# Tail of the PE schedule in the GNN kernel: order inside the output projection, and extra PE work before the last aggregation

A Trainium2 kernel in raw Bass, reviewed for correctness before it was run.

## The reference

~~~python
import numpy as np
import jax
import jax.numpy as jnp
def _softmax(x, axis=-1):
    return jax.nn.softmax(x, axis=axis)
def _gelu(x):
    return jax.nn.gelu(x, approximate=True)
def _silu(x):
    return jax.nn.silu(x)
def _sigmoid(x):
    return jax.nn.sigmoid(x)
def _layernorm(x, axis=-1, eps=1e-05):
    m = jnp.mean(x, axis=axis, keepdims=True)
    v = jnp.var(x, axis=axis, keepdims=True)
    return (x - m) / jnp.sqrt(v + eps)
def _scatter_add(tgt, idx, src, axis=0):
    return tgt.at[idx].add(src)
def _segment_sum(src, seg, n):
    return jax.ops.segment_sum(src, seg, n)
kernel_name = 'mk_gnn_preln_d1_gnn_r8_42dbf4'
def setup_inputs(seed: int=0):
    np.random.seed(seed)
    _w = jnp.asarray
    def _rec_inputs():
        import jax
        import jax.numpy as jnp
        _gk = jax.random.key(seed)
        x = -0.0003713 + 1 * jax.random.normal(jax.random.fold_in(_gk, 1), (12500, 128), jnp.float32)
        src = jax.random.randint(jax.random.fold_in(_gk, 2), (200000,), 0, 12500, jnp.int32)
        dst = jax.random.randint(jax.random.fold_in(_gk, 3), (200000,), 0, 12500, jnp.int32)
        _o = jnp.argsort(dst, stable=True)
        src = src[_o]
        dst = dst[_o]
        edge_weight = jax.random.uniform(jax.random.fold_in(_gk, 12), (200000,), jnp.float32, 0.0, 0.999999)
        return (x, src, dst, edge_weight)
    x, src, dst, edge_weight = _rec_inputs()
    def _L0_gnn_setup():
        import jax
        import jax.numpy as jnp
        import numpy as np
        N = 12500
        D = 128
        M = 200000
        TOPK = 16
        DECAY_LAMBDA = 1.0
        key = jax.random.key(seed)
        ks = jax.random.split(key, 7)
        scale = 1.0 / np.sqrt(D)
        return {'node_feats': jax.random.normal(ks[0], (N, D), jnp.float32), 'edge_index': jax.random.randint(ks[1], (2, M), 0, N, dtype=jnp.int64), 'edge_dt': jax.random.uniform(ks[2], (M,), jnp.float32), 'W_self': jax.random.normal(ks[3], (D, D), jnp.float32) * scale, 'W_msg': jax.random.normal(ks[4], (D, D), jnp.float32) * scale, 'W_Q': jax.random.normal(ks[5], (D, D), jnp.float32) * scale, 'W_K': jax.random.normal(ks[6], (D, D), jnp.float32) * scale}
    _L0_gnn_all = _L0_gnn_setup()
    _L0_gnn_in = {k: v for k, v in _L0_gnn_all.items() if k in ('W_self', 'W_msg', 'W_Q', 'W_K')}
    del _L0_gnn_all
    return {'x': x, 'src': src, 'dst': dst, 'edge_weight': edge_weight, 'L0_gnn_W_self': _L0_gnn_in['W_self'], 'L0_gnn_W_msg': _L0_gnn_in['W_msg'], 'L0_gnn_W_Q': _L0_gnn_in['W_Q'], 'L0_gnn_W_K': _L0_gnn_in['W_K']}
def reference(x, src, dst, edge_weight, L0_gnn_W_self, L0_gnn_W_msg, L0_gnn_W_Q, L0_gnn_W_K):
    import jax
    import jax.numpy as jnp
    def _L0_gnn_ref(node_feats, edge_index, edge_dt, W_self, W_msg, W_Q, W_K):
        import jax
        import jax.numpy as jnp
        import numpy as np
        N = 12500
        D = 128
        M = 200000
        TOPK = 16
        DECAY_LAMBDA = 1.0
        n, d = node_feats.shape
        src, dst = (edge_index[0], edge_index[1])
        Qv = node_feats @ W_Q.T
        Ku = node_feats @ W_K.T
        score = jnp.einsum('md,md->m', Qv[dst], Ku[src]) * (1.0 / np.sqrt(d))
        score = score * jnp.exp(-DECAY_LAMBDA * edge_dt)
        order = jnp.lexsort((-score, dst))
        dst_s = dst[order]
        src_s = src[order]
        score_s = score[order]
        seg_start = jnp.searchsorted(dst_s, dst_s, side='left')
        rank = jnp.arange(dst_s.shape[0]) - seg_start
        keep = rank < TOPK
        neg_inf = jnp.float32(-jnp.inf)
        score_m = jnp.where(keep, score_s, neg_inf)
        seg_max = jax.ops.segment_max(score_m, dst_s, num_segments=n, indices_are_sorted=True)
        w = jnp.where(keep, jnp.exp(score_m - seg_max[dst_s]), 0.0)
        denom = jax.ops.segment_sum(w, dst_s, num_segments=n, indices_are_sorted=True)
        alpha = w / jnp.where(denom[dst_s] > 0, denom[dst_s], 1.0)
        msgs = node_feats[src_s] @ W_msg.T
        agg = jax.ops.segment_sum(alpha[:, None] * msgs, dst_s, num_segments=n, indices_are_sorted=True)
        return jax.nn.relu(node_feats @ W_self.T + agg)
    edge_index = jnp.stack([src, dst])
    h = jnp.maximum(_layernorm(x, axis=-1), 0.0)
    x = x + _L0_gnn_ref(h, edge_index, edge_weight, L0_gnn_W_self, L0_gnn_W_msg, L0_gnn_W_Q, L0_gnn_W_K)
    return x
_drawn_inputs = setup_inputs
def setup_inputs(seed=0):
    import zlib
    import numpy as np
    out = dict(_drawn_inputs(seed))
    spreads = {}
    factors = {}
    for name, (base, spread) in spreads.items():
        noise = np.random.default_rng([zlib.crc32(name.encode()), seed]).standard_normal(out[name].shape)
        drawn = base * np.exp(spread * noise) if base else spread * noise
        out[name] = jnp.asarray(drawn.astype(out[name].dtype))
    for name, factor in factors.items():
        out[name] = (out[name] * factor).astype(out[name].dtype)
    return out
~~~

## The kernel before

This version passed the check below.

Parts that the change does not touch are left out, as marked.

~~~python
import itertools
import concourse.bass as bass
from concourse import mybir
from contextlib import ExitStack
class Line:
    def __init__(self, sem, names, last=None, final=None):
        self.sem, self.names = sem, names
        self.last, self.final = last, final
        self.done = 0
    def order(self, b):
        return self.final if self.last is not None and b == self.last else self.names
    def mark(self, ins, b, name):
        at = b * len(self.names) + self.order(b).index(name)
        assert at == self.done, (b, name, self.done)
        self.done += 1
        ins.then_inc(self.sem, 1)
    def at(self, b, name):
        return b * len(self.names) + self.order(b).index(name) + 1
    def wait(self, eng, b, name):
        if b >= 0:
            eng.wait_ge(self.sem, self.at(b, name))
def gnn_kernel(nc, x, src, dst, ew, w_self, w_msg, w_q, w_k, out):
    f32, i32, bf16, i16 = mybir.dt.float32, mybir.dt.int32, mybir.dt.bfloat16, mybir.dt.int16
    ALU, ACT, AX = mybir.AluOpType, mybir.ActivationFunctionType, mybir.AxisListType
    N, D, M = 12500, 128, 200000
    NB, B = 125, 100
    T, TP, SLOT = 18, 18, 48
    DW = 3 * SLOT + 2
    CAP = T * 128
    RUN = 1600
    NR = M // RUN
    MP = M + CAP
    ROWS = 98
    SCALE = 1.0 / D ** 0.5
    NEG = -3.0e38
    TAKEN = -3.4e38
    LEAST = -2.0e38
    TINY = 1.0e-30
    EPS = 1e-5
    GG = [4, 4, 4, 2, 4]
    GQ = [4, 4, 4, 4, 2]
    OC = [0, 6, 12, 18]
    RED = [8, 10]
    GP = [5, 5, 4, 4]
    SURE = 16
    AHEAD = 8
    CH = [16, 16, 16, 16, 16, 18]
    NCH = len(CH)
    C0 = [sum(CH[:c]) for c in range(NCH + 1)]
    RAW = 4
    NE = 7
    NI = 6
    LEAD_AT = 79
    LEAD_THEN = 71
    LEAD_LESS = 34
    NM = 3
    PIECE = 4
    LEAD = 5
    CP = [1, 1, 1, 1, 3, 9]
    H = nc.dram_tensor("H_table", [N, D], f32, kind="Internal").ap()
    D16 = nc.dram_tensor("D16_table", [1, MP], i16, kind="Internal").ap()
    META = nc.dram_tensor("META_table", [4, MP], f32, kind="Internal").ap()
    ctx = ExitStack()
    with ctx:
        def sb(name, shape, dt=f32):
            return ctx.enter_context(nc.sbuf_tensor(name, shape, dt))
        def pb(name):
            return ctx.enter_context(nc.psum_tensor(name, [128, 512], f32))
        def sem(name):
            return ctx.enter_context(nc.semaphore(name))
# ... lines 71 to 74 left out
        boffp = sb("boffp", [128, B])
        identb = sb("identb", [128, 128], bf16)
        thr = sb("thr", [128, 1])
        ones = sb("ones", [128, 1])
        wts = sb("wts", [128, 4, 128])
        A = sb("A", [128, 128])
        WsT = sb("WsT", [128, 128])
        WmT = sb("WmT", [128, 128])
        zc = sb("zc", [128, 1])
        epsc = sb("epsc", [128, 1])
        X = sb("X", [128, ROWS, 128])
# ... lines 86 to 98 left out
        Z = sb("Z", [128, 2 * T * 128])
# ... lines 100 to 118 left out
        MR = [sb(f"MR{q}", [128, 128]) for q in range(NM)]
# ... lines 120 to 123 left out
        xb = [sb(f"xb{q}", [128, 128]) for q in range(2)]
        hT = [sb(f"hT{q}", [128, 128]) for q in range(5)]
        G3 = [sb(f"G3{q}", [128, 3, 128], bf16) for q in range(2)]
        Gr = sb("Gr", [128, 128])
        Et = [sb(f"E{q}", [128, T * 128]) for q in range(2)] + [Z[:, 0:T * 128], Z[:, T * 128:2 * T * 128]] + [
            X[:, a:a + T, :].rearrange("p t d -> p (t d)") for a in (26 - T, 26, 26 + T)]
        P = X[:, 26 + 2 * T:26 + 3 * T, :].rearrange("p t d -> p (t d)")
        junk = X[:, 26 + 3 * T:26 + 4 * T, :].rearrange("p t d -> p (t d)")
        OT = [sb(f"OT{q}", [128, T, 128], bf16) for q in range(3)]
        O = [sb(f"O{q}", [128, T * 128], bf16) for q in range(3)]
# ... lines 134 to 138 left out
        XL = X[0:NR, 73:98, :].rearrange("p r d -> p (r d)")
# ... lines 140 to 154 left out
        DEG = sb("DEG", [128, B])
        CNT = sb("CNT", [128, B])
# ... lines 157 to 166 left out
        V = sb("V", [128, 3])
# ... lines 168 to 179 left out
        FM = sb("FM", [128, 4])
# ... lines 181 to 184 left out
        FE, FOT, FO, GF, DG, FW, FP, UA, EQ, KP, CU = (X[:, k, :] for k in range(11))
        C1, C2 = X[:, 12:14, :].rearrange("p a b -> p (a b)"), X[:, 14:16, :].rearrange("p a b -> p (a b)")
        FC = 16 + 128
# ... lines 188 to 190 left out
        pB, pC = pBC[:, 0:128], pBC[:, 128:256]
        pG = [pb(f"pG{g}") for g in range(3)]
        pS = pb("pS")
        pHM, pL = pS[:, 160:160 + TP], pS[:, 192:192 + TP]
        pU = pb("pU")
        pO = pU[:, 128:256]
        pT = pb("pT")
        def gx(g):
            return pG[g][:, :] if g < 3 else pS[:, 256:512] if g == 3 else pT[:, :]
        s_x = [sem(f"s_x{c}") for c in range(NCH)]
        s_w = sem("s_w")
# ... lines 202 to 226 left out
        SEL = ["deg", "pen", "Shm", "Sl", "Sm", "m8a", "top", "mr1", "m8b", "thr", "cnt", "rec", "Vh", "Vr", "Vm", "Vl"]
        VM = Line(sem("VM"), [f"s{g}" for g in range(5)] + ["r0", "r1", "sd", "sh", "sr", "sm", "sl", "sw", "D"], last=B - 1,
                  final=["s0", "s1", "s2", "r0", "s3", "s4", "r1", "sd", "sh", "sr", "sm", "sl", "sw", "D"])
        VW = Line(sem("VW"), SEL + ["we", "dx", "ge", "gr", "w"])
        VF = Line(sem("VF"), ["fin"])
        VA = Line(sem("VA"), ["idx", "dec", "D01"])
        VB = Line(sem("VB"), ["Gr", "Gl"])
        VO = Line(sem("VO"), ["O0", "O1", "O2"])
        PG = Line(sem("PG"), ["Gx0", "Gx1", "Gx2", "Gx3"])
        PX = Line(sem("PX"), ["Gx4"])
        PT = Line(sem("PT"), [f"T{g}" for g in range(5)])
        PM = Line(sem("PM"), ["agg0", "agg1", "agg2", "agg3", "out"])
        PS_ = Line(sem("PSc"), ["Sc"])
        PW = Line(sem("PW"), ["Wx"])
        PA = Line(sem("PA"), ["mT"])
        PB = Line(sem("PB"), ["hT", "G"])
        LP = Line(sem("LP"), ["P2", "P3"])
        AC = Line(sem("AC"), ["cp"])
        AX_ = Line(sem("AX"), ["den"])
        AE = Line(sem("AE"), ["ed"])
        AT = Line(sem("AT"), [f"T{g}" for g in range(5)])
        AU = Line(sem("AU"), ["U"])
        AM = Line(sem("AM"), ["P0", "P1", "P2", "P3"])
        AB = Line(sem("AB"), ["hT", "Gh", "Gm"])
# ... lines 251 to 267 left out
        shares = ["rstd", "nmr", "n", "h"]
        vn = ["zero", "ident", "identb", "mr0", "msf", "pad16", "pad", "rawd", "neq", "val", "scan", "c1", "winr", "win", "wini",
              "ctmp", "carry", "slot"]
        vn += [f"{k}0" for k in moments] + ["cnt2", "rb", "rbrow", "rbf", "al", "alf", "step", "cp"] + [f"{k}0" for k in shares]
# ... lines 272 to 276 left out
        VS = Once(s_v, vn)
# ... lines 278 to 280 left out
        AS = Once(s_a, an + ["A", "WsT", "WmT", f"h{NCH - 1}", "zero2"] + [f"{k}{b}" for b in range(RAW) for k in ("rsqrt", "raw")])
        PS = Once(s_p, ["src0", "smp", "last", "rb", "A", "WsT", "WmT"])
        IO = Once(s_io, ["iota", "pidx", "boff", "boffp", "thr", "eid", "cmask"])
# ... lines 284 to 292 left out
        RUNS = [(0, 112), (112, NR)]
        R_ = slice(0, NB)
# ... lines 295 to 298 left out
        def fetch(e, v):
            for k in (0, 1, 3):
                last = e.dma_start(FM[:, k:k + 1], META[k, bass.ds(v["e0"], 128)].rearrange("(p a) -> p a", a=1),
                                   allow_slow_non_contiguous=True).then_inc(s_fl, 16)
            return last
        SCORES = [
# ... lines 305 to 312 left out
            step("ACT", lambda e, v: e.activation(FO[R_, :], pA[R_, 0:128], ACT.Copy)),
            step("PE", lambda e, v: e.matmul(pB[:, 0:128], lhsT=FO[R_, :], rhs=GF[R_, :], start=True, stop=True)),
            step("DVE", lambda e, v: e.tensor_tensor_reduce(out=DG, in0=FE, in1=pB[:, 0:128], scale=1.0, scalar=0.0,
                                                            op0=ALU.mult, op1=ALU.add, accum_out=fs[:, 0:1])),
            step("DVE", lambda e, v: e.tensor_tensor(fs[:, 1:2], fs[:, 0:1], FM[:, 3:4], ALU.mult)),
            step("DVE", lambda e, v: e.tensor_scalar(DG, ident[:, :], fs[:, 1:2], None, ALU.mult)),
            step("PE", lambda e, v: e.matmul(pS[R_, 0:128], lhsT=FOT[:, R_], rhs=DG, start=True, stop=True)),
            step("DVE", lambda e, v: e.tensor_scalar(EQ[R_, :], FO[R_, :], 1.0, -NEG, ALU.subtract, ALU.mult)),
            step("DVE", lambda e, v: e.tensor_tensor(C1[R_, 16:FC], pS[R_, 0:128], EQ[R_, :], ALU.add)),
        ]
        BEST = [
# ... lines 324 to 328 left out
        MIX = [
# ... lines 330 to 338 left out
            step("ACT", lambda e, v: e.activation(FP[:, R_], pB[:, R_], ACT.Copy)),
            step("PE", lambda e, v: e.matmul(pU[:, R_], lhsT=FE, rhs=FP[:, R_], start=True, stop=True)),
            step("DVE", lambda e, v: e.tensor_tensor(UA[:, R_], UA[:, R_], pU[:, R_], ALU.add)),
        ]
        HEAVY = [
            step("SP", lambda e, v: (e.dma_start(hb[0][R_, :], H[bass.ds(v["b"] * NB, NB), :]).then_inc(s_fl, 16),
                                     e.dma_start(xb[0][R_, :], x[bass.ds(v["b"] * NB, NB), :]).then_inc(s_fl, 16)), 2),
            step("DVE", lambda e, v: (e.memset(UA, 0.0), e.memset(C1[:, 0:16], NEG), e.memset(tie[:, 0:1], 0.0),
                                      e.tensor_copy(bcol[:, :], boff[:, bass.ds(v["b"], 1)]))[-1]),
            step("PE", lambda e, v: e.transpose(pB[:, R_], hb[0][R_, :], ident[R_, R_])),
            step("ACT", lambda e, v: e.activation(hT[0][:, R_], pB[:, R_], ACT.Copy)),
            step("PE", lambda e, v: e.matmul(pA[R_, 0:128], lhsT=hT[0][:, R_], rhs=A[:, :], start=True, stop=True)),
            step("ACT", lambda e, v: e.activation(GF[R_, :], pA[R_, 0:128], ACT.Copy)),
            repeat("edges", SCORES + BEST),
# ... lines 353 to 358 left out
            repeat("edges", SCORES + MIX),
            step("PE", lambda e, v: (e.matmul(pO[R_, :], lhsT=hT[0][:, R_], rhs=WsT[:, :], start=True, stop=False),
                                     e.matmul(pO[R_, :], lhsT=UA[:, R_], rhs=WmT[:, :], start=False, stop=True))[-1]),
            step("DVE", lambda e, v: e.scalar_tensor_tensor(ob[0][R_, :], pO[R_, :], 0.0, xb[0][R_, :], ALU.max, ALU.add)),
            step("SP", lambda e, v: e.dma_start(out[bass.ds(v["b"] * NB, NB), :], ob[0][R_, :]).then_inc(s_fl, 16), 1),
        ]
        FLAGS = [
# ... lines 366 to 374 left out
            step("DVE", lambda e, v: e.scalar_tensor_tensor(hot[R_, :], DEG[R_, :], float(SLOT), hot[R_, :], ALU.is_gt, ALU.max)),
            step("PE", lambda e, v: e.matmul(pS[0:1, 0:B], lhsT=ones[R_, :], rhs=hot[R_, :], start=True, stop=True)),
            step("DVE", lambda e, v: e.scalar_tensor_tensor(hrow[:, 0:B], pS[0:1, 0:B], 0.0, hrow[:, 2 * B:3 * B], ALU.is_gt, ALU.max)),
            step("DVE", lambda e, v: (e.tensor_copy(hint[:, 0:B], hrow[:, 0:B]),
# ... lines 379 to 381 left out
        CLOSE = [step("SP", None)]
# ... lines 383 to 442 left out
        def _(eng):
            eng.dma_start(ms[:, :], src[0:T * 128].rearrange("(t e) -> t e", e=128)).then_inc(s_ms, 16)
            for p, q in RUNS:
                eng.dma_start(rawi[p:q, 1:], dst2[p:q, :]).then_inc(s_dst, 16)
            eng.dma_start(rawi[1:NR, 0:1], dst2[0:NR - 1, RUN - 1:RUN], allow_slow_non_contiguous=True).then_inc(s_dst, 16)
            def pieces(c):
                return [(0, 112, r, min(r + PIECE, C0[c + 1])) for r in range(C0[c], C0[c + 1], PIECE)] + [(112, 127, C0[c], C0[c + 1])]
# ... lines 450 to 471 left out
            def load_h(b):
                q = b % 2
                PB.wait(eng, b - 2, "hT")
                eng.dma_start(hb[q][0:NB, :], H[b * NB:(b + 1) * NB, :]).then_inc(s_hb[q], 16)
            def load_x(b):
                q = b % 2
                VF.wait(eng, b - 2, "fin")
                eng.dma_start(xb[q][0:NB, :], x[b * NB:(b + 1) * NB, :]).then_inc(s_xb[q], 16)
            def store(b):
                VF.wait(eng, b, "fin")
                eng.dma_start(out[b * NB:(b + 1) * NB, :], ob[b % 2][0:NB, :]).then_inc(s_st[b % 2], 16)
            VS.wait(eng, "cp")
            eng.wait_ge(s_mt, 112)
# ... lines 485 to 541 left out
        def _(eng):
            small = dict(allow_small_or_imprecise_dtypes=True)
            IO.mark(eng.iota(iota[:, :], pattern=[[1, 128]], base=0, channel_multiplier=0, **small), "iota")
            IO.mark(eng.iota(pidx[:, :], pattern=[[0, 1]], base=0, channel_multiplier=1, **small), "pidx")
            IO.mark(eng.iota(boff[:, :], pattern=[[NB, B]], base=0, channel_multiplier=0, **small), "boff")
            IO.mark(eng.iota(boffp[:, :], pattern=[[NB, B]], base=0, channel_multiplier=1, **small), "boffp")
            IO.mark(eng.iota(thr[:, :], pattern=[[0, 1]], base=0, channel_multiplier=NB, **small), "thr")
            IO.mark(eng.iota(eid, pattern=[[1, RUN]], base=0, channel_multiplier=RUN, **small), "eid")
            IO.mark(eng.iota(cmask[:, :], pattern=[[-1, NR]], base=0, channel_multiplier=1, **small), "cmask")
# ... lines 551 to 636 left out
        def _(eng):
# ... lines 638 to 646 left out
            VS.mark(eng.tensor_scalar(ident[:, :], iota[:, :], pidx[:, 0:1], None, ALU.is_equal), "ident")
            VS.mark(eng.tensor_scalar(identb[:, :], iota[:, :], pidx[:, 0:1], None, ALU.is_equal), "identb")
            for q in range(NM):
                last = eng.memset(MR[q][:, :], 0.0)
# ... lines 651 to 667 left out
            PS.wait(eng, "smp")
            VS.mark(eng.tensor_scalar(wjunk[:, 0:NR], pG[0][:, 0:NR], thr[:, 0:1], 0.0, ALU.is_lt, ALU.add,
                                      accum_out=cnt1[:, :]), "c1")
            VS.wait(eng, "c1")
# ... lines 672 to 675 left out
            PS.wait(eng, "last")
            VS.mark(eng.scalar_tensor_tensor(ctmp[:, :], cmask[:, :], 0.0, pG[1][0:NR, 0:NR], ALU.is_gt, ALU.mult), "ctmp")
            VS.wait(eng, "ctmp")
            VS.mark(eng.tensor_reduce(carry[:, :], ctmp[:, :], AX.X, ALU.min), "carry")
# ... lines 680 to 714 left out
            R = slice(0, NB)
# ... lines 716 to 790 left out
            def finish(b):
# ... lines 792 to 794 left out
                if b >= 2:
                    eng.wait_ge(s_st[q], 16 * (b // 2))
                yield VF.mark(eng.scalar_tensor_tensor(ob[q][R, :], pO[R, :], 0.0, xb[q][R, :], ALU.max, ALU.add), b, "fin")
            def scores(b):
                if b < RAW:
# ... lines 800 to 908 left out
            def last_rows():
# ... lines 910 to 912 left out
                eng.wait_ge(s_st[q], 16 * ((B - 1) // 2))
                eng.scalar_tensor_tensor(ob[q][R, :], pO[R, :], 0.0, xb[q][R, :], ALU.max, ALU.add).then_inc(VF.sem, 1)
            for b in range(B + 1):
                picks = some(b - 1, choose)
# ... lines 917 to 941 left out
                if b == B:
                    c = b - 1
                    VW.wait(eng, c, "w")
                    for g in (2, 3):
                        for t in range(p0[g], p0[g] + GP[g]):
                            last = eng.tensor_scalar(weighted(c)[:, t * 128:t * 128 + NB], OT[c % 3][:, t, 0:NB], w[:, t:t + 1], None, ALU.mult)
                        LP.mark(last, 0, f"P{g}")
                    walk(FLAGS[6:])
# ... lines 950 to 958 left out
        def _(eng):
            def put(row, tile):
                for p, q in RUNS:
                    eng.dma_start(META[row, 0:M].rearrange("(p r) -> p r", r=RUN)[p:q, :], tile[p:q, :]).then_inc(s_mt, 16)
            VS.wait(eng, "mr0")
            eng.activation(ex[:, 0:1], zc[:, :], ACT.Exp)
            eng.wait_ge(s_src, 32)
            AS.mark(eng.activation(srcf, srci, ACT.Copy), "srcf")
            AS.wait(eng, "srcf")
            put(0, srcf)
            VS.wait(eng, "rawd")
            AS.mark(eng.activation(dst16[:, :], rawd[:, 1:], ACT.Copy), "d16")
            AS.wait(eng, "d16")
            eng.wait_ge(s_ew, 32)
            AS.mark(eng.activation(dec, ewt[:, :], ACT.Exp, bias=zc[0:NR, :], scale=-1.0), "dec")
            AS.wait(eng, "dec")
            put(3, dec)
            VS.wait(eng, "pad")
            eng.dma_start(META[0:4, M:MP], pad[:, :]).then_inc(s_mt, 16)
            eng.dma_start(D16[0:1, M:MP], pad16[:, :]).then_inc(s_md, 16)
            VS.wait(eng, "slot")
            put(2, stt[:, :])
            for p, q in RUNS:
                eng.dma_start(D16[0, 0:M].rearrange("(p r) -> p r", r=RUN)[p:q, :], dst16[p:q, :]).then_inc(s_md, 16)
            def root(c):
                a, z = C0[c], C0[c + 1]
                VS.wait(eng, f"var{c}")
                AS.mark(eng.activation(rstd[:, a:z], var[:, a:z], ACT.Sqrt, bias=epsc[:, :], scale=1.0 / D), f"sq{c}")
            def apply(c):
                VS.wait(eng, f"nmr{c}")
                for r in range(C0[c] + CP[c], C0[c + 1]):
                    last = eng.activation(X[:, r, :], X[:, r, :], ACT.Relu, bias=nmr[:, r:r + 1], scale=rstd[:, r:r + 1])
                AS.mark(last, f"h{c}")
            def clear(buffers, name):
                for q in buffers:
                    last = eng.activation(Et[q][:, 16 * 128:], zc[:, 0:1].to_broadcast([128, (T - 16) * 128]), ACT.Copy)
                AS.mark(last, name)
            root(0)
            apply(0)
            eng.wait_ge(s_mt, 112)
            VS.wait(eng, "cnt2")
            clear((2, 3), "zero1")
            root(1)
            root(2)
            apply(1)
            for c in range(3, NCH):
                root(c)
                apply(c - 1)
            PS.wait(eng, "WmT")
            AS.mark(eng.activation(A[:, :], pB, ACT.Copy, scale=SCALE), "A")
            AS.mark(eng.activation(WsT[:, :], pG[2][:, 0:128], ACT.Copy), "WsT")
            AS.mark(eng.activation(WmT[:, :], pT[:, 0:128], ACT.Copy), "WmT")
            apply(NCH - 1)
            eng.wait_ge(s_ht, 16 * nht)
            clear((4, 5, 6), "zero2")
            def raw_root(b):
                f = 1 if b else 0
                VS.wait(eng, f"rvar{b}")
                AS.mark(eng.activation(rrstd[:, b, f:], rvar[:, b, f:], ACT.Sqrt, bias=epsc[:, :], scale=1.0 / D), f"rsqrt{b}")
            def raw_apply(b):
                f = 1 if b else 0
                VS.wait(eng, f"rnmr{b}")
                for t in range(f, T):
                    rows = Et[b][:, t * 128:(t + 1) * 128]
                    last = eng.activation(rows, rows, ACT.Relu, bias=rnmr[:, b, t:t + 1], scale=rrstd[:, b, t:t + 1])
                AS.mark(last, f"raw{b}")
            def turn(b):
                PM.wait(eng, b - 5, "out")
                eng.wait_ge(PB.sem, PB.at(b, "hT"))
                AB.mark(eng.activation(hT[b % 5][:, 0:NB], pC[:, 0:NB], ACT.Copy), b, "hT")
            def split(b):
                q = b % 2
                eng.wait_ge(PB.sem, PB.at(b, "G"))
                PG.wait(eng, b - 2, "Gx3")
                PX.wait(eng, b - 2, "Gx4")
                AB.mark(eng.activation(G3[q][0:NB, 0, :], pB[0:NB, :], ACT.Copy), b, "Gh")
            def split_rest(b):
                VB.wait(eng, b, "Gr")
                AB.mark(eng.activation(G3[b % 2][0:NB, 1, :], Gr[0:NB, :], ACT.Copy), b, "Gm")
            def turned_nodes(b, g):
                eng.wait_ge(PT.sem, PT.at(b, f"T{g}"))
                AT.mark(eng.activation(OT[b % 3][:, q0[g]:q0[g] + GQ[g], :].rearrange("p t n -> p (t n)"),
                                       pT[:, 0:GQ[g] * 128], ACT.Copy), b, f"T{g}")
            def share(b):
                for t in range(SURE - AHEAD, SURE):
                    landed(eng, b - 1, t)
                eng.wait_ge(s_er, b)
                PM.wait(eng, b - NE, "agg3")
                at = eng.value_load(cprow[0:1, b:b + 1], min_val=0, max_val=(T - 1) * 128)
                AC.mark(eng.activation(Et[b % NE][:, 0:128], Et[(b - 1) % NE][:, bass.ds(at, 128)], ACT.Copy), b - 1, "cp")
            VS.wait(eng, "cp")
            def mixed(b):
                PM.wait(eng, b, "agg3")
                AU.mark(eng.activation(Us[:, 0:NB], pU[:, 0:NB], ACT.Copy), b, "U")
            def best(b):
                eng.wait_ge(VW.sem, VW.at(b, "m8b"))
                AX_.mark(eng.activation(ex[0:NB, 0:16], v8[0:NB, :], ACT.Exp, bias=V[0:NB, 0:1], accum_out=den[0:NB, :]), b, "den")
            def above(b):
                eng.wait_ge(VW.sem, VW.at(b, "dx"))
                AE.mark(eng.activation(ed[:, :], dx[:, :], ACT.Exp), b, "ed")
            def shares_of(c, g):
                for t in range(p0[g], p0[g] + GP[g]):
                    last = eng.activation(weighted(c)[:, t * 128:t * 128 + NB], OT[c % 3][:, t, 0:NB], ACT.Copy, scale=w[:, t:t + 1])
                AM.mark(last, c, f"P{g}")
            raw_root(0)
            turn(0)
            split(0)
            split_rest(0)
            turn(1)
            raw_apply(0)
            split(1)
            raw_root(1)
            split_rest(1)
            for g in range(5):
                turned_nodes(0, g)
            AS.wait(eng, "raw0")
            share(1)
            raw_apply(1)
            AS.wait(eng, "raw1")
            share(2)
            for b in range(B + 2):
                c = b - 1
                if 0 <= b - 2 < B:
                    mixed(b - 2)
                if b + 2 < B:
                    turn(b + 2)
                if b + 1 < B:
                    turned_nodes(b + 1, 0)
                if b + 2 < B:
                    split(b + 2)
                if 3 <= b + 1 < B:
                    share(b + 1)
                if b + 1 < B:
                    turned_nodes(b + 1, 1)
                    turned_nodes(b + 1, 2)
                if 0 <= c < B:
                    best(c)
                if b + 1 < B:
                    turned_nodes(b + 1, 3)
                    turned_nodes(b + 1, 4)
                if b + 2 < B:
                    split_rest(b + 2)
                if 0 <= c < B:
                    above(c)
                    VW.wait(eng, c, "w")
                    if c < B - 1:
                        PM.wait(eng, c - 1, "agg3")
                for g in range(4):
                    if 0 <= c < B and (c < B - 1 or g < 2):
                        shares_of(c, g)
                if b + 2 in range(2, RAW):
                    raw_root(b + 2)
                    raw_apply(b + 2)
                    AS.wait(eng, f"raw{b + 2}")
            walk, general = relay(eng, "ACT")
            walk(FLAGS)
            general()
        @block.tensor
        def _(eng):
            VS.wait(eng, "msf")
            VS.wait(eng, "ident")
            PS.mark(eng.transpose(pA[:, 0:T], msf[:, :], ident[0:T, 0:T]), "src0")
            VS.wait(eng, "rawd")
            PS.mark(eng.matmul(pG[0][:, 0:NR], lhsT=rawd[:, 1:2].to_broadcast([NR, 128]), rhs=ident[0:NR, 0:NR],
                               start=True, stop=True), "smp")
            VS.wait(eng, "scan")
            PS.mark(eng.matmul(pG[1][0:NR, 0:NR], lhsT=stt[:, RUN - 1:RUN].to_broadcast([NR, NR]),
                               rhs=ident[0:NR, 0:NR], start=True, stop=True), "last")
            VS.wait(eng, "rb")
            PS.mark(eng.matmul(pU[0:1, 0:128], lhsT=rb[:, 0:1], rhs=ident[:, :], start=True, stop=True), "rb")
            def prep_a(b):
                q = b % NM
                eng.wait_ge(s_mr[q], 48 * (b // NM + 1))
                VA.wait(eng, b - 1, "D01")
                PA.mark(eng.transpose(pA, MR[q][:, :], ident[:, :]), b, "mT")
            def turn(b):
                q = b % 2
                eng.wait_ge(s_hb[q], 16 * (b // 2 + 1))
                VB.wait(eng, b - 1, "Gr")
                PB.mark(eng.transpose(pC[:, 0:NB], hb[q][0:NB, :], ident[0:NB, 0:NB]), b, "hT")
            def project(b):
                AB.wait(eng, b, "hT")
                PB.mark(eng.matmul(pB[0:NB, :], lhsT=hT[b % 5][:, 0:NB], rhs=A[:, :], start=True, stop=True), b, "G")
            def expand(b, g):
                for k in range(GG[g]):
                    t = g0[g] + k
                    for i in range(3):
                        last = eng.matmul(gx(g)[:, k * 128:(k + 1) * 128], lhsT=O[b % 3][0:NB, t * 128:(t + 1) * 128],
                                          rhs=G3[b % 2][0:NB, i, :], start=(i == 0), stop=(i == 2))
                return last
            def turn_nodes(b, g):
                if g == 0:
                    VM.wait(eng, b - 1, "s4")
                else:
                    AT.wait(eng, b, f"T{g - 1}")
                for k in range(GQ[g]):
                    t = q0[g] + k
                    last = eng.matmul(pT[:, k * 128:(k + 1) * 128], lhsT=O[b % 3][0:NB, t * 128:(t + 1) * 128],
                                      rhs=identb[0:NB, :], start=True, stop=True)
                PT.mark(last, b, f"T{g}")
            def output(d):
                AU.wait(eng, d, "U")
                eng.matmul(pO[0:NB, :], lhsT=hT[d % 5][:, 0:NB], rhs=WsT[:, :], start=True, stop=False)
                PM.mark(eng.matmul(pO[0:NB, :], lhsT=Us[:, 0:NB], rhs=WmT[:, :], start=False, stop=True), d, "out")
            def gather_weights(b):
                VW.wait(eng, b, "Vl")
                VW.wait(eng, b - 1, "we")
                for t in range(T):
                    last = eng.matmul(pW[:, t, :, :].rearrange("p i v -> p (i v)"), lhsT=O[b % 3][0:NB, t * 128:(t + 1) * 128],
                                      rhs=V3[0:NB, :, :].rearrange("p i v -> p (i v)"), start=True, stop=True)
                PW.mark(last, b, "Wx")
            def aggregate(d, places=(0, 1, 2, 3)):
                VF.wait(eng, d - 1, "fin")
                for k in places:
                    g = k if d < B - 1 else (2, 0, 3, 1)[k]
                    if d < B - 1 or g < 2:
                        AM.wait(eng, d, f"P{g}")
                    else:
                        LP.wait(eng, 0, f"P{g}")
                    for t in range(p0[g], p0[g] + GP[g]):
                        last = eng.matmul(pU[:, 0:NB], lhsT=Et[d % NE][:, t * 128:(t + 1) * 128], rhs=weighted(d)[:, t * 128:t * 128 + NB],
                                          start=(k == 0 and t == p0[g]), stop=(k == 3 and t == p0[g] + GP[g] - 1))
                    PM.mark(last, d, f"agg{k}")
            def scatter_scores(b):
                VM.wait(eng, b, "D")
                for t in range(T):
                    last = eng.matmul(pS[:, 0:3 * SLOT + 1], lhsT=OT[b % 3][:, t, :], rhs=Dm[:, t, 0:3 * SLOT + 1], start=(t == 0), stop=(t == T - 1))
                PS_.mark(last, b, "Sc")
            VA.wait(eng, 0, "idx")
            for b in range(LEAD):
                prep_a(b)
            eng.wait_ge(s_w, 64)
            PS.mark(eng.matmul(pB, lhsT=wts[:, 0, :], rhs=wts[:, 1, :], start=True, stop=True), "A")
            PS.mark(eng.transpose(pG[2][:, 0:128], wts[:, 2, :], ident[:, :]), "WsT")
            PS.mark(eng.transpose(pT[:, 0:128], wts[:, 3, :], ident[:, :]), "WmT")
            AS.wait(eng, "WmT")
            VS.wait(eng, "rbf")
            for b in range(2):
                turn(b)
                project(b)
            VO.wait(eng, 0, "O2")
            VB.wait(eng, 0, "Gl")
            for g in range(4):
                PG.mark(expand(0, g), 0, f"Gx{g}")
            for g in range(5):
                turn_nodes(0, g)
            AT.wait(eng, 0, "T4")
            PX.mark(expand(0, 4), 0, "Gx4")
            prep_a(5)
            walk, general = relay(eng, "PE")
            for b in range(B + 2):
                c, d = b - 1, b - 2
                if b + 2 < B:
                    turn(b + 2)
                if b + 1 < B:
                    VO.wait(eng, b + 1, "O2")
                    turn_nodes(b + 1, 0)
                    VB.wait(eng, b + 1, "Gl")
                    PG.mark(expand(b + 1, 0), b + 1, "Gx0")
                if b + 2 < B:
                    project(b + 2)
                if b + 1 < B:
                    turn_nodes(b + 1, 1)
                    PG.mark(expand(b + 1, 1), b + 1, "Gx1")
                if d >= 0:
                    output(d)
                if b + 1 < B:
                    turn_nodes(b + 1, 2)
                    PG.mark(expand(b + 1, 2), b + 1, "Gx2")
                    turn_nodes(b + 1, 3)
                if 0 <= c < B:
                    gather_weights(c)
                if b == B - 1:
                    aggregate(c, (0, 1, 2))
                if b + 1 < B:
                    turn_nodes(b + 1, 4)
                if b < B:
                    VM.wait(eng, b, "D")
                    if b + 1 < B:
                        PG.mark(expand(b + 1, 3), b + 1, "Gx3")
                    scatter_scores(b)
                if b == B - 1:
                    aggregate(c, (3,))
                if b + LEAD + 1 < B:
                    VW.wait(eng, c, "we")
                    prep_a(b + LEAD + 1)
                if b + 1 < B:
                    AT.wait(eng, b + 1, "T4")
                    PX.mark(expand(b + 1, 4), b + 1, "Gx4")
                if b == B:
                    walk(FLAGS)
                if 0 <= c < B and b != B - 1:
                    aggregate(c)
            general()
_INS = ["x", "src", "dst", "edge_weight", "L0_gnn_W_self", "L0_gnn_W_msg", "L0_gnn_W_Q", "L0_gnn_W_K"]
def kernel(**inputs):
    import numpy as _np
    import concourse.bacc as _bacc
    from concourse import mybir as _mybir
    from concourse.bass_utils import run_bass_kernel_spmd as _run
    nc = _bacc.Bacc("TRN2", target_bir_lowering=False, num_devices=1)
    arrays, args = {}, []
    for name in _INS:
        a = _np.ascontiguousarray(inputs[name])
        arrays[f"in_{name}"] = a
        args.append(nc.dram_tensor(f"in_{name}", a.shape, _mybir.dt.from_np(a.dtype), kind="ExternalInput").ap())
    args.append(nc.dram_tensor("out_0", (12500, 128), _mybir.dt.float32, kind="ExternalOutput").ap())
    gnn_kernel(nc, *args)
    r = _run(nc, [arrays], core_ids=[0])
    return _np.asarray(r.results[0]["out_0"])
~~~

## The change

The output projection of a block is a two-matmul group in `pO`: node features times `WsT`, then the aggregated messages times `WmT`. Only the second needs `Us`, so the first is issued ahead of the wait for ACT's copy and fills time in which PE would stand idle. In trip `b == B`, five bf16 matmuls into the spare bank `pG[0]` keep the PE array busy while the last weights are formed, so that the final aggregation runs at the full clock. Results and semaphore counts are meant to stay as they were.

~~~diff
--- before.py
+++ after.py
@@ -1156,10 +1156,10 @@
                     last = eng.matmul(pT[:, k * 128:(k + 1) * 128], lhsT=O[b % 3][0:NB, t * 128:(t + 1) * 128],
                                       rhs=identb[0:NB, :], start=True, stop=True)
                 PT.mark(last, b, f"T{g}")
             def output(d):
+                eng.matmul(pO[0:NB, :], lhsT=hT[d % 5][:, 0:NB], rhs=WsT[:, :], start=True, stop=False)
                 AU.wait(eng, d, "U")
-                eng.matmul(pO[0:NB, :], lhsT=hT[d % 5][:, 0:NB], rhs=WsT[:, :], start=True, stop=False)
                 PM.mark(eng.matmul(pO[0:NB, :], lhsT=Us[:, 0:NB], rhs=WmT[:, :], start=False, stop=True), d, "out")
             def gather_weights(b):
                 VW.wait(eng, b, "Vl")
                 VW.wait(eng, b - 1, "we")
@@ -1246,8 +1246,11 @@
                     AT.wait(eng, b + 1, "T4")
                     PX.mark(expand(b + 1, 4), b + 1, "Gx4")
                 if b == B:
                     walk(FLAGS)
+                    for k in range(5):
+                        eng.matmul(pG[0][:, :], lhsT=identb[:, :], rhs=OT[c % 3][:, 4 * (k % 4):4 * (k % 4) + 4, :].rearrange("p t n -> p (t n)"),
+                                   start=True, stop=True)
                 if 0 <= c < B and b != B - 1:
                     aggregate(c)
             general()
 _INS = ["x", "src", "dst", "edge_weight", "L0_gnn_W_self", "L0_gnn_W_msg", "L0_gnn_W_Q", "L0_gnn_W_K"]
~~~

## The check

The check is the build for the chip, then a run in the instruction-level simulator with its race detector on. The run must end, and the outputs must be finite and agree with the reference within bounds. The ways it can end:

A. it passes
B. a data race: two accesses to the same memory (SBUF, PSUM or DRAM) that nothing orders, a PSUM bank conflict among them
C. a semaphore race: a wait that different increments can meet, or an increment or clear that is not ordered with a wait and can change what the wait sees
D. deadlock or hang: instructions wait on each other for ever, whether the build finds the cycle, the simulator stops, or the run times out
E. NaN or inf turns up in an output or on the way
F. wrong values: finite, but they differ from the reference by more than the check allows
G. a read of memory that was never written or still holds another tile's data, or an access out of bounds
H. the build refuses the kernel: no space, an operand or instruction that the hardware rules do not allow, or a check of the builder such as low-precision accumulation
I. the chip stops the program with an error

## The review, before the run

**`output(d)` and the bank of `pU`.** This place deserves the least trust. `pO = pU[:, 128:256]` lies in the same 2 KiB bank as the aggregate `pU[:, 0:NB]`, and both cover all four partition quadrants. ACT reads the aggregate in `mixed(d)`: `PM.wait(eng, b, "agg3")`, then `activation(Us[:, 0:NB], pU[:, 0:NB], ACT.Copy)`, marked `U`. The old code waited on `U` before PE touched the bank again. The new code issues the `start=True` matmul into `pO` first, so something else must order it after ACT's read.

Steady state, b ≤ 98 (B = 100): ACT runs `mixed(b - 2)` first in its trip, then `turn(b + 2)`, then `turned_nodes(b + 1, 0)`. PE reaches `output(b - 2)` only after `turn_nodes(b + 1, 1)`, which waits for `AT` `T0` of block b + 1. ACT completes in order, so that mark implies `U` of b - 2. At b = 98 this still holds, through `T0` of block 99. These trips are safe, and the moved wait was already met there.

Trip b = 99, d = 97: `b + 2 < B` and `b + 1 < B` are both false, so `turn`, `turn_nodes`, `expand` and `project` are all skipped. PE's last work in trip 98 is `aggregate(97)`, which ends by marking `agg3`. The next PE instruction is now the `pO` matmul. The same `agg3` mark releases ACT's read of `pU[:, 0:NB]`. Nothing orders the two.

An fp32 matmul with 128 output columns and an ACT read of 125 columns start from the same event, so they can overlap in time too. Trip 100 (d = 98, after `aggregate(c, (3,))`) and trip 101 (d = 99, after the last `aggregate`) have the same shape.

The columns are disjoint, so no value is overwritten. The Trainium skill's PSUM page still counts this as a collision: two engines in one bank and quadrant, disjoint columns included. The kernel respects that rule elsewhere. `turn` waits for `VB` `Gr` before writing `pC`, although `Gr` reads only `pB`. `aggregate` waits for `fin`, which reads only `pO`.

**Other hazards of the moved matmul.** `fin(d-1)` reads `pO`; `aggregate(d)` opens with `VF.wait(eng, d - 1, "fin")`, so that read is over. `hT[d % 5]` was waited for in `project(d)`, and its reuse is held by `PM.wait(eng, b - 5, "out")`. `start=True` clears written-bits over the bank but not data, and the aggregation group is already closed. The second matmul still accumulates onto `pO`, and the next aggregate starts with its own `start=True`.

**Extra matmuls into `pG[0]`.** In trip 100, c = 99. The DVE reads of `pG[0]` for block 99 precede `VM` `D` of 99, which `scatter_scores(99)` waited for. The visible FLAGS steps use `pS`, not this bank. `OT[99 % 3]` was completed by `T4` of 99, waited for before `expand(99, 4)`. DVE and ACT only read it here, so the sharing is read with read.

Slices start at 0, 4, 8, 12, 0 and end by 16, inside T = 18. Each gives 512 fp32 columns, one bank, with bf16 on both operands. `OT` is written across all 128 columns, because `identb[0:NB, :]` supplies zeros for the last three. No visible reader uses the result; `general()` comes later in PE order.

**Semaphores and progress.** No mark or wait is added or removed. `PM` keeps agg0 to agg3, then `out`. Moving the wait later on PE adds no dependency for ACT, so there is no deadlock.

**Numerics.** The sums and their order are unchanged. If the checker compared only bytes, this would pass; that is the main way the forecast could be wrong.

Chances: A 0.18, B 0.74, C 0.01, D 0.01, E 0.01, F 0.01, G 0.01, H 0.02, I 0.01.

Forecast: B

## The result

The version failed with a data race.

~~~text
PsumBankConflict: PSUM bank conflict (core 0): Activation READ(pU) and the earlier PE WRITE(pU) both use PSUM bank 6, partitions 0-31, and nothing orders them: the earlier instruction is PE instruction #13012 and engine Activation is only synchronized with PE instructions through #13011. Two engines may not access one 2048-byte PSUM bank within the same 32-partition quadrant at the same time, reads included and whether or not their bytes overlap (here partitions 0-124 on PE and 0-127 on Activation): the bank is one single-ported RAM per partition and the hardware does not arbitrate. On trn2 the NEFF runs to completion and NRT reports TRAINIUM_NC_ERROR_TYPE_PSUM_COLLISION (NRT_EXEC_COMPLETED_WITH_ERR, code 1004), a colliding read can return corrupted data and a colliding Activation or DVE write is mostly dropped; measured for every pairing of a PE write, an Activation read or write and a DVE read or write in one block, clean across quadrants and across banks. Order the two with a semaphore wait, or put them on different banks. (neuron-cc's scheduler fences such pairs, in a pass concourse does not run; Tile serializes the accesses to each PSUM bank.)
Prior Instruction I-50116 :  PE Matmult out=[dt.float32@pU_set+128:[[512, 125], [1, 128]]] in=[dt.float32@WsT_set:[[128, 128], [1, 128]], dt.float32@hT2_set:[[128, 128], [1, 125]]] start_tensor_calc=True stop_tensor_calc=False tile_size=(128, 128) tile_position=(0, 0) 
Current Instruction I-34562 : ACT Activation wait:S[PM]>=489 out=[dt.float32@Us_set:[[128, 128], [1, 125]]] in=[dt.float32@pU_set:[[512, 128], [1, 125]], 0, 1, 0] func=ActivationFunctionType.Copy  update:S[AU]++1
~~~

## The repair

A later version passed the same check. Against the failing version:

~~~diff
--- before.py
+++ after.py
@@ -1150,21 +1150,25 @@
                 if g == 0:
                     VM.wait(eng, b - 1, "s4")
                 else:
                     AT.wait(eng, b, f"T{g - 1}")
                 for k in range(GQ[g]):
                     t = q0[g] + k
                     last = eng.matmul(pT[:, k * 128:(k + 1) * 128], lhsT=O[b % 3][0:NB, t * 128:(t + 1) * 128],
                                       rhs=identb[0:NB, :], start=True, stop=True)
                 PT.mark(last, b, f"T{g}")
+            def keep_pace(n):
+                for k in range(n):
+                    eng.matmul(pG[0][:, :], lhsT=identb[:, :], rhs=OT[(B - 1) % 3][:, 4 * (k % 4):4 * (k % 4) + 4, :].rearrange("p t n -> p (t n)"),
+                               start=True, stop=True)
             def output(d):
+                AU.wait(eng, d, "U")
                 eng.matmul(pO[0:NB, :], lhsT=hT[d % 5][:, 0:NB], rhs=WsT[:, :], start=True, stop=False)
-                AU.wait(eng, d, "U")
                 PM.mark(eng.matmul(pO[0:NB, :], lhsT=Us[:, 0:NB], rhs=WmT[:, :], start=False, stop=True), d, "out")
             def gather_weights(b):
                 VW.wait(eng, b, "Vl")
                 VW.wait(eng, b - 1, "we")
                 for t in range(T):
                     last = eng.matmul(pW[:, t, :, :].rearrange("p i v -> p (i v)"), lhsT=O[b % 3][0:NB, t * 128:(t + 1) * 128],
                                       rhs=V3[0:NB, :, :].rearrange("p i v -> p (i v)"), start=True, stop=True)
                 PW.mark(last, b, "Wx")
             def aggregate(d, places=(0, 1, 2, 3)):
@@ -1220,18 +1224,20 @@
                 if b + 1 < B:
                     turn_nodes(b + 1, 1)
                     PG.mark(expand(b + 1, 1), b + 1, "Gx1")
                 if d >= 0:
                     output(d)
                 if b + 1 < B:
                     turn_nodes(b + 1, 2)
                     PG.mark(expand(b + 1, 2), b + 1, "Gx2")
                     turn_nodes(b + 1, 3)
+                if b == B:
+                    keep_pace(5)
                 if 0 <= c < B:
                     gather_weights(c)
                 if b == B - 1:
                     aggregate(c, (0, 1, 2))
                 if b + 1 < B:
                     turn_nodes(b + 1, 4)
                 if b < B:
                     VM.wait(eng, b, "D")
                     if b + 1 < B:
@@ -1241,21 +1247,19 @@
                     aggregate(c, (3,))
                 if b + LEAD + 1 < B:
                     VW.wait(eng, c, "we")
                     prep_a(b + LEAD + 1)
                 if b + 1 < B:
                     AT.wait(eng, b + 1, "T4")
                     PX.mark(expand(b + 1, 4), b + 1, "Gx4")
                 if b == B:
                     walk(FLAGS)
-                    for k in range(5):
-                        eng.matmul(pG[0][:, :], lhsT=identb[:, :], rhs=OT[c % 3][:, 4 * (k % 4):4 * (k % 4) + 4, :].rearrange("p t n -> p (t n)"),
-                                   start=True, stop=True)
+                    keep_pace(6)
                 if 0 <= c < B and b != B - 1:
                     aggregate(c)
             general()
 _INS = ["x", "src", "dst", "edge_weight", "L0_gnn_W_self", "L0_gnn_W_msg", "L0_gnn_W_Q", "L0_gnn_W_K"]
 def kernel(**inputs):
     import numpy as _np
     import concourse.bacc as _bacc
     from concourse import mybir as _mybir
     from concourse.bass_utils import run_bass_kernel_spmd as _run
~~~

## Which parts matter

Each of these was run through the same check:

- only the part of the repair at lines 1159 to 1161 (from `def output(d):`) of the failing version: passed the check

## Why

**The fault.** `output(d)` now issues `eng.matmul(pO[0:NB, :], lhsT=hT[d % 5][:, 0:NB], rhs=WsT[:, :], start=True, stop=False)` before `AU.wait(eng, d, "U")`. `pO = pU[:, 128:256]` lies in the 2 KiB bank that holds the aggregate `pU[:, 0:NB]`. ACT reads that aggregate in `mixed(d)`, after `PM.wait(eng, b, "agg3")`, and marks `U`. The old order kept PE out of the bank until the read was done.

**Which trip.** `PM` has five names per block, and `agg3` is the fourth. Its target for block b is 5b + 4, so `S[PM]>=489` gives b = 97. The tool's PE matmul reads `hT2_set`, and 97 % 5 = 2 agrees. This is `output(97)` in PE trip 99, where d = b - 2.

**Order of events.**

- PE trip 98 ends with `aggregate(97)`, because c = 97 and b is not B - 1. Its last matmul carries the `agg3` mark that brings `PM` to 489.
- In PE trip 99, `b + 2 < B` and `b + 1 < B` are both false. `turn`, `turn_nodes`, `expand` and `project` are skipped, so `output(97)` comes first and its `pO` matmul directly follows the marked one.
- ACT trip 99 starts with `mixed(97)`, released by that same mark.

The message fits: ACT is synchronized with PE through #13011, and the prior access is #13012, the next instruction. Its output is `pU_set+128` on partitions 0-124. ACT reads columns 0 to 124 on partitions 0-127. The bytes are disjoint, but the bank and quadrant are shared.

**Why earlier trips are clean.** Up to trip 98, PE reaches `output(b - 2)` after `turn_nodes(b + 1, 1)`, which waits for `AT` `T0` of block b + 1. ACT issues `mixed(b - 2)` before `turned_nodes(b + 1, 0)` in the same trip, so `U` is already implied. The conflict therefore first appears at d = 97.

**The repair.** The lines that matter put `AU.wait(eng, d, "U")` back ahead of both `pO` matmuls. This is a cure: `U` is marked by the ACT copy itself, so PE cannot enter the bank until that read has finished. The run of this part alone passed.

The rest has nothing to do with the fault. `keep_pace` wraps the extra `pG[0]` matmuls, raises five to six after `walk(FLAGS)`, and adds five before `gather_weights` in trip 100. The partial run kept the original five and passed, so they were harmless in this check.

**What is lost.** Up to trip 98 the `U` wait is already implied, so moving it gained nothing there. In the last trips the early matmul was early only by entering the bank with nothing to order it against ACT's read. Putting `pO` in another bank, as the tool suggests, might keep the early issue if a bank is free (not run).

**Not settled.** The printed message covers one pair. By the code, d = 98 (after `aggregate(c, (3,))`) and d = 99 (after the last `aggregate`) have the same shape, but no report for them is shown. Neither speed nor output values of the failing version are shown.

## On a chip

It can do harm on a chip if the two accesses overlap in time: the Trainium skill's page "PSUM — Partial Sum Buffer" reports a TensorE write against a ScalarE read in one bank and quadrant, disjoint columns included, as raising `PSUM_COLLISION` with status 1004 and mostly wrong data for the reader. Here the reader fills `Us`, so output rows of the last blocks could be wrong. ACT's read is released by the aggregate's last matmul, and the `pO` matmul follows that matmul in PE order with no wait between, but no chip run of this kernel shows that the two overlap.

## The review in hindsight

The review forecast B and named the pair, the bank and the trip that the tool's message points to. The deciding step was to ask what else ordered PE after ACT's read, and then to go past the steady state: "Trip b = 99, d = 97: `b + 2 < B` and `b + 1 < B` are both false, so `turn`, `turn_nodes`, `expand` and `project` are all skipped." Trips up to 98 are covered by `T0`, so a look at a middle trip alone would have closed the question wrongly.

It also did not let disjoint columns settle the matter, and it cleared the `pG[0]` matmuls, which the partial run bears out.

One small flaw: it supported the bank rule with "although `Gr` reads only `pB`". The code that produces `Gr` is among the lines left out, so that was an inference stated as fact. The example from `aggregate` and `fin`, whose `pO` read is printed, was the better support.

## What to carry to other kernels

When an instruction is moved above a wait, list everything the wait ordered, not only the operand it is named for. In PSUM that includes every access by another engine to the same bank and quadrant, even on disjoint columns. Then check the last trips of a pipelined loop, where guards such as `if b + 1 < B` remove the instructions whose waits gave the ordering by accident. A removed ordering can be invisible in steady state and appear only there.
